# A change to a kernel

A Trainium2 kernel in raw Bass. Each change is traced through the code before it is run; then its result is given, and at the end why.

## The inputs

From the reference program:

~~~python
kernel_name = 'mk_adj_preln_d1_adj_r2_2ffb13'
_drawn_inputs = setup_inputs
def setup_inputs(seed: int=0):
    np.random.seed(seed)
    _w = jnp.asarray
    def _rec_inputs():
        import jax
        import jax.numpy as jnp
        _gk = jax.random.key(seed)
        x = -0.0001538 + 1 * jax.random.normal(jax.random.fold_in(_gk, 1), (64, 128, 384), jnp.float32)
        _a = jax.random.bernoulli(jax.random.fold_in(_gk, 2), 0.125, (64, 128, 128))
        _af = _a.astype(jnp.float32)
        _af = _af * jax.random.uniform(jax.random.fold_in(_gk, 3), (64, 128, 128), jnp.float32, 0.05, 0.999992)
        adj = _af
        return (x, adj)
    x, adj = _rec_inputs()
    def _L0_gnn_setup():
        import jax, jax.numpy as jnp
        import numpy as np
        B, N, D, H = (8, 512, 384, 12)
        HD = D // H
        def _split_heads(x):
            b, n, _ = x.shape
            return x.reshape(b, n, H, HD).transpose(0, 2, 1, 3)
        key = jax.random.key(seed)
        ks = jax.random.split(key, 10)
        input_graph = jax.random.normal(ks[0], (B, N, D), dtype=jnp.float32)
        u = jax.random.uniform(ks[1], (B, N, N), dtype=jnp.float32)
        keep = jax.random.uniform(ks[2], (B, N, N)) < 0.15
        adj = jnp.where(keep, u, 0.0)
        s = 1.0 / np.sqrt(D)
        Wq = jax.random.normal(ks[3], (D, D), dtype=jnp.float32) * s
        bq = jnp.zeros((D,), dtype=jnp.float32)
        Wk = jax.random.normal(ks[4], (D, D), dtype=jnp.float32) * s
        bk = jnp.zeros((D,), dtype=jnp.float32)
        Wv = jax.random.normal(ks[5], (D, D), dtype=jnp.float32) * s
        bv = jnp.zeros((D,), dtype=jnp.float32)
        beta = jnp.asarray(0.1, dtype=jnp.float32)
        return {'input_graph': input_graph, 'adj': adj, 'Wq': Wq, 'bq': bq, 'Wk': Wk, 'bk': bk, 'Wv': Wv, 'bv': bv, 'beta': beta}
    _L0_gnn_all = _L0_gnn_setup()
    _L0_gnn_in = {k: v for k, v in _L0_gnn_all.items() if k in ('Wq', 'bq', 'Wk', 'bk', 'Wv', 'bv', 'beta')}
    del _L0_gnn_all
    return {'x': x, 'adj': adj, 'L0_gnn_Wq': _L0_gnn_in['Wq'], 'L0_gnn_bq': _L0_gnn_in['bq'], 'L0_gnn_Wk': _L0_gnn_in['Wk'], 'L0_gnn_bk': _L0_gnn_in['bk'], 'L0_gnn_Wv': _L0_gnn_in['Wv'], 'L0_gnn_bv': _L0_gnn_in['bv'], 'L0_gnn_beta': _L0_gnn_in['beta']}
def setup_inputs(seed=0):
    import zlib
    import numpy as np
    out = dict(_drawn_inputs(seed))
    spreads = {'L0_gnn_bq': (0.0, 0.8), 'L0_gnn_bk': (0.0, 0.8), 'L0_gnn_bv': (0.0, 0.1)}
    factors = {}
    for name, (base, spread) in spreads.items():
        noise = np.random.default_rng([zlib.crc32(name.encode()), seed]).standard_normal(out[name].shape)
        drawn = base * np.exp(spread * noise) if base else spread * noise
        out[name] = jnp.asarray(drawn.astype(out[name].dtype))
    for name, factor in factors.items():
        out[name] = (out[name] * factor).astype(out[name].dtype)
    return out
~~~

## The kernel

This version passes the check below. Parts that the changes do not touch are left out, as marked.

~~~python
from contextlib import ExitStack
import concourse.bass as bass
from concourse import mybir
F32 = mybir.dt.float32
F32R = mybir.dt.float32r
ALU = mybir.AluOpType
ACT = mybir.ActivationFunctionType
HEADS = 12
GROUP = 4
EPS = 1e-5
MASKED = -9.0e15
LARGEST = 3.4028234663852886e38
TURN = -1.0
MASK_ORDER = [1, 0, 2, 3]
RING = 8
# ... lines 16 to 25 left out
def gnn_attention(nc, x, adj, wq, bq, wk, bk, wv, bv, beta, out):
    B, N, D = x.shape
    HD = D // HEADS
    P = 128
    KC = D // P
    HC = P // HD
    NG = B // GROUP
    SCALE = float(HD) ** -0.5
    assert N == P and D % P == 0 and P % HD == 0 and KC == 3 and HC == 4 and NG == 16
# ... lines 35 to 41 stand in the diff
        def sb(name, shape, dt=F32):
            return ctx.enter_context(nc.sbuf_tensor(name, shape, dt))
        def pb(name, shape):
            return ctx.enter_context(nc.psum_tensor(name, shape, F32))
        def sem(name):
            return ctx.enter_context(nc.semaphore(name))
        w_raw = sb("w_raw", [P, KC, 3 * D])
        w_hi = sb("w_hi", [P, KC, 3 * D], F32R)
        w_lo = sb("w_lo", [P, KC, 3 * D], F32R)
        ident = sb("ident", [P, P])
# ... lines 52 to 54 left out
        bv_rows = sb("bv_rows", [P, D])
# ... lines 56 to 59 left out
        x_ring = sb("x_ring", [P, RING * GROUP * D])
# ... lines 61 to 66 left out
        RUN = 2 * KC * HD
# ... lines 68 to 77 left out
        probs = sb("probs", [P, 2, HC, KC, N])
# ... lines 79 to 86 left out
        probsT = sb("probsT", [P, KC, HC * N])
# ... lines 88 to 95 left out
        PT_ps = pb("PT_ps", [P, 2, 512])
        G_ps = pb("G_ps", [P, 2, 512])
# ... lines 98 to 100 left out
        w_loaded = [sem(f"w_loaded{c}") for c in range(3)]
        bq_loaded, const_loaded = sem("bq_loaded"), sem("const_loaded")
        ident_zeroed, ident_ready = sem("ident_zeroed"), sem("ident_ready")
        consts_set = sem("consts_set")
        w_first = sem("w_first")
        w_hi_ready, w_lo_dve, w_lo_pool = sem("w_hi_ready"), sem("w_lo_dve"), sem("w_lo_pool")
        bq_ready, beta_ready = sem("bq_ready"), sem("beta_ready")
        x_first = [sem(f"x_first{i}") for i in range(GROUP + 3)]
        x_loaded = [sem(f"x_loaded{i}") for i in range(2 * GROUP)]
        adj_loaded = [sem(f"adj_loaded{i}") for i in range(2)]
        bn6_ready, stats_ready, eps_added, rstd_ready = sem("bn6_ready"), sem("stats_ready"), sem("eps_added"), sem("rstd_ready")
        xhat_ready, xhat_by_scalar, shift_ready = sem("xhat_ready"), sem("xhat_by_scalar"), sem("shift_ready")
        hT_in_psum = sem("hT_in_psum")
        rows_written = [sem(f"rows_written{i}") for i in range(2)]
        blocks_moved, hT_ready = [sem(f"blocks_moved{i}") for i in range(2)], sem("hT_ready")
        h_hi_stored, h_lo_stored = sem("h_hi_stored"), sem("h_lo_stored")
        qk_in_psum = sem("qk_in_psum")
        qk_stored = sem("qk_stored")
        mask_ready, bias_ready = sem("mask_ready"), sem("bias_ready")
        v_in_psum, v_stored = sem("v_in_psum"), sem("v_stored")
        scores_in_psum, mask_begun = sem("scores_in_psum"), sem("mask_begun")
        masked_one, masked, masked_four = sem("masked_one"), sem("masked"), sem("masked_four")
        probs_ready = [sem(f"probs_ready{m}") for m in range(KC)]
        probs_rows_written, probs_blocks_moved = sem("probs_rows_written"), [sem(f"probs_blocks_moved{i}") for i in range(2)]
        pT_in_psum = [sem(f"pT_in_psum{m}") for m in range(KC)]
# ... lines 126 to 135 stand in the diff
                self.i, self.off, self.s = i, off, s
                self.static = isinstance(i, int)
                n = 2 * i + off if self.static else FIRST_LOOP
                self.X = n < X_GROUPS
                self.M = X_GROUPS <= n <= NG - 2
                self.T = self.X or self.M
                self.P = 0 <= n <= NG - 1
                self.A = 1 <= n <= NG
                self.E = 0 <= 4 * (n - 1) + s - 1 < B
                self.O = 0 <= 4 * (n - 1) + s - 2 < B
                self.F = self.static and n >= NG
                self.L = self.O and not self.E
# ... lines 148 to 157 stand in the diff
                self.t = self.count(1)
                self.a = self.count(-1)
                self.e = self.a - 1
                self.o = self.a - 2
                if self.static and not self.T:
                    self.t = B
                self.norms, self.act_norms, self.stats = [self.count(2)], ([], [], []), [self.count(2) + 1]
                self.masks, self.parts = [self.count(0)], [s]
                if self.static:
                    if n == -1:
                        self.norms, self.stats = [], [GROUP] if s == GROUP - 1 else []
                    elif n == 0:
# ... lines 170 to 173 left out
                    elif n == 1 and s == 0:
                        self.norms, self.stats, self.masks = [], [12, 13], [3]
                        self.act_norms = [10, 11], [], []
                    elif n == 1 and s == 1:
# ... lines 178 to 192 left out
            def ring(self, d, s):
                half, low = (self.off + d) // 2, (self.off + d) % 2
                return ((self.i + half) % (RING // 2)) * (2 * GROUP * D) + (low * GROUP + s) * D
# ... lines 196 to 199 left out
            def place(self, q):
                if self.static:
                    return q % (2 * GROUP), q % (RING * GROUP) * D
# ... lines 203 to 205 left out
                return (self.par * GROUP + s) % (2 * GROUP), self.ring(2, s) if s < GROUP else self.ring(3, 0)
        def outT_last(m):
            return S_ps[:, m, 0:N]
        def pT_bank(z, m):
# ... lines 210 to 215 stand in the diff
            return isinstance(q, int) and GROUP <= q < 3 * GROUP
        def wait_xhat(eng, q):
            if by_scalar(q):
                eng.wait_ge(xhat_by_scalar, q - GROUP + 1)
            elif isinstance(q, int) and q < GROUP:
# ... lines 221 to 223 left out
        def started(count):
            return not isinstance(count, int) or count > 0
# ... lines 226 to 228 left out
        def hT_bank(z, s):
            return PT_ps[:, s % 2, 0:D] if z.P else S_ps[:, s, 0:D]
        def hT_of(z, s):
            return hT[:, s % 2, :] if z.M else hT_bank(z, s)
        def all_slots(body):
            for n in range(-1, NG + 1):
# ... lines 235 to 253 left out
        def _(sp):
            def load_first(q):
                sp.dma_start(x_ring[:, q * D:(q + 1) * D], x[q, :, :]).then_inc(x_first[q], 16)
            def load_weights(c, w, first, last, landed):
                sp.dma_start(w_raw[:, :, c * D + first:c * D + last], w.rearrange("(k p) n -> p k n", p=P)[:, :, first:last]).then_inc(landed, 16)
# ... lines 259 to 263 left out
            with nc.allow_non_contiguous_dma(reason="bias columns, once"):
                sp.dma_start(bq_raw[:, :], bq.rearrange("(m p) -> p m", p=P)).then_inc(bq_loaded, 16)
            load_first(GROUP + 1)
            load_weights(1, wk, 0, D, w_loaded[1])
            with nc.allow_non_contiguous_dma(reason="bias columns, once"):
                sp.dma_start(bk_col[:, :], bk.rearrange("(m p) -> p m", p=P)).then_inc(const_loaded, 16)
            sp.dma_start(x_ring[:, (GROUP + 2) * D:2 * GROUP * D].rearrange("p (s d) -> p s d", s=GROUP - 2), x_v[:, 1, 2:, :]).then_inc(x_first[GROUP + 2], 16)
            sp.dma_start(bv_rows[:, :], bv.rearrange("(a n) -> a n", a=1).broadcast_to([P, D])).then_inc(const_loaded, 16)
            sp.dma_start(beta_col[:, :], beta.rearrange("(a n) -> a n", a=1).broadcast_to([P, 1])).then_inc(const_loaded, 16)
            load_weights(2, wv, 0, D, w_loaded[2])
            def write_rows(pair):
                sp.dma_start(xhat_rows[pair, :, :], xhat_blocks[:, pair * HC * RUN:(pair + 1) * HC * RUN]).then_inc(rows_written[pair], 16)
            def read_blocks(pair, first, last):
                at = pair * HC * RUN
                for c in range(first, last):
                    came = xhat_rows[pair, :, c * RUN:(c + 1) * RUN].rearrange("(r p) n -> p r n", r=HC)
                    goes = xhat_moved[c * HD:(c + 1) * HD, at:at + HC * RUN].rearrange("p (r n) -> p r n", r=HC)
                    sp.dma_start(goes, came).then_inc(blocks_moved[pair], 16)
            def load_ahead(z):
                if z.T and z.s == 1:
                    if started(z.groups(0)):
                        sp.wait_ge(bias_ready, z.count(0) - 1)
                    sp.dma_start(adj_in[(z.par + 1) % 2][:, :, :],
                                 adj_v[:, bass.ds(z.groups(1), 1), :, :].rearrange("q g s k -> q (g s) k")).then_inc(adj_loaded[(z.par + 1) % 2], 16)
                if not (z.static and z.groups(3) >= NG):
                    if z.s == 0 and not (z.static and z.groups(0) <= 0):
                        sp.wait_ge(stats_ready, z.count(2))
                    for q in LOADS[z.s]:
                        sp.dma_start(x_ring[:, bass.ds(z.ring(3, q), D)],
                                     x_v[:, bass.ds(z.groups(3), 1), q, :].rearrange("t g d -> t (g d)")).then_inc(x_loaded[(z.par + 1) % 2 * GROUP + q], 16)
            def read_probs(z):
                sp.wait_ge(probs_rows_written, 16 * (z.e + 1))
                for c in range(HC):
                    came = probs_rows[(z.s - 1) % 2, :, c * FOUR:(c + 1) * FOUR].rearrange("(r p) n -> p r n", r=HC)
                    goes = probs_moved[c * HD:(c + 1) * HD, (z.s - 1) % 2, :].rearrange("p (r n) -> p r n", r=HC)
                    sp.dma_start(goes, came).then_inc(probs_blocks_moved[(z.s - 1) % 2], 16)
            def read_out(z, first, last):
                half = z.s // 2
                if first == 0:
                    sp.wait_ge(out_rows_written, 16 * z.pairs_written())
                for b in range(first, last):
                    came = out_rows[half, :, b * SIX:(b + 1) * SIX].rearrange("(j p) n -> p j n", j=HC)
                    goes = out_moved[b * HD:(b + 1) * HD, half, :].rearrange("p (j n) -> p j n", j=HC)
                    sp.dma_start(goes, came).then_inc(out_blocks_moved[half], 16)
            def write_probs(z):
                sp.wait_ge(probs_ready[0], z.a + 1)
                sp.dma_start(probs_rows[z.s % 2, :, :], probs_blocks[:, :]).then_inc(probs_rows_written, 16)
            def slot(z):
                first = z.static and z.groups(0) == 0
                begin = z.static and z.groups(0) == 1
                if first:
                    load_ahead(z)
                if begin:
                    if z.s == 0:
                        write_probs(z)
                        read_blocks(0, 0, HC)
# ... lines 320 to 326 stand in the diff
                if z.M and z.s == 0:
                    wait_xhat(sp, z.count(1) + GROUP - 1)
                    write_rows(1)
                if out_here:
                    read_out(z, 0, 1)
                if xhat_here and z.s == GROUP - 1:
                    sp.wait_ge(rows_written[0], 16 * z.groups(1))
                    if not first:
                        read_blocks(0, 0, 2)
                if z.M and z.s == 1:
                    sp.wait_ge(rows_written[1], 16 * z.groups(0))
                    read_blocks(1, 0, 2)
                if z.R and not begin:
                    read_probs(z)
                if out_here:
# ... lines 342 to 346 left out
                if z.W and z.s % 2 == 1:
                    half = 1 - z.s // 2
                    sp.wait_ge(outT_stored, z.o + 1)
                    sp.dma_start(out_rows[half, :, :], out_blocks[half]).then_inc(out_rows_written, 16)
# ... lines 351 to 357 stand in the diff
                    load_ahead(z)
                if z.L:
                    for m in range(KC):
                        sp.wait_ge(third_ready, m + 1)
                        sp.dma_start(out[z.o, :, m * P:(m + 1) * P], y[:, GROUP - 1, m * P:(m + 1) * P]).then_inc(out_written[GROUP - 1], 16)
            slots(sp, slot)
            for place in range(GROUP):
                sp.wait_ge(out_written[place], 16 * (NG if place < GROUP - 1 else NG + KC - 1))
        @block.gpsimd
        def _(pool):
            nc.gpsimd.memset(minus_half[:, :], -0.5).then_inc(consts_set, 1)
            nc.gpsimd.memset(eps_col[:, :], EPS).then_inc(consts_set, 1)
            nc.gpsimd.memset(ident[:, :], 0.0).then_inc(ident_zeroed, 1)
            pool.wait_ge(ident_zeroed, 1)
            nc.gpsimd.affine_select(out=ident[:, :], in_=ident[:, :], compare_op=ALU.not_equal, fill=1.0, base=0,
                                    pattern=[[-1, P]], channel_multiplier=1).then_inc(ident_ready, 1)
            pool.wait_ge(consts_set, 2)
            def deviation(q, s):
                pool.wait_ge(stats_ready, q + 1)
                nc.gpsimd.tensor_tensor(var_eps[:, s:s + 1], meanvar[:, s, 1:2], eps_col[:, :], ALU.add).then_inc(eps_added, 1)
# ... lines 378 to 390 left out
            def quotient(z, d):
                pool.wait_ge(rinv_ready, z.o + 1 - d)
                back = z.s - 2 - d
                place, half = back % GROUP, back // 2 % 2
                pool.wait_ge(out_blocks_moved[half], 16 * HC * (z.written(d) + 1))
                came = out_moved[:, half, :].rearrange("p (j s n) -> p s j n", j=HC, s=2)[:, z.s % 2 ^ d % 2, :, :].rearrange("p j (m d) -> p j m d", m=KC)
                if started(z.written(d)):
                    pool.wait_ge(out_written[place], 16 * z.written(d))
                nc.gpsimd.tensor_tensor(y[:, place, :].rearrange("p (j m d) -> p j m d", j=HC, m=KC), came,
                                        rinv[:, place, :].rearrange("p (j m) -> p j m", m=KC).unsqueeze(3).broadcast_to([P, HC, KC, HD]),
                                        ALU.mult).then_inc(moved_normalised, 1)
            def slot(z):
                if z.static and z.T and not z.P and z.s == 0:
# ... lines 404 to 408 left out
                for d in z.moved + z.turned:
                    back = z.s - 2 - d
                    at = z.ring(back // GROUP - 1, back % GROUP)
                    if d in z.moved:
                        quotient(z, d)
                        pool.wait_ge(moved_normalised, z.o + 1 - d)
# ... lines 415 to 421 stand in the diff
                        weights_low(KC + z.s)
            slots(pool, slot)
        @block.scalar
        def _(act):
            split = iter(SPLIT_ORDER)
            def weights_high():
                part = next(split)
                act.wait_ge(w_loaded[part // KC] if part else w_first, 16)
# ... lines 430 to 437 stand in the diff
                    act.wait_ge(masked, z.e + 1)
                    if started(z.e - 1):
                        act.wait_ge(rinv_ready, z.e - 1)
                for j in range(HC):
# ... lines 442 to 448 stand in the diff
                else:
                    act.wait_ge(masked, z.a + 1)
                if started(z.a - 1):
                    act.wait_ge(rinv_ready, z.a - 1)
# ... lines 453 to 456 left out
                for j in range(HC):
                    last = nc.scalar.activation(blocks[:, j, :, :], probs[:, a, j, 0, :].rearrange("p (c e) -> p c e", c=HC), ACT.Exp,
                                                bias=negmax[:, a, j * KC:j * KC + 1], scale=TURN, accum_out=rowsum[:, a, j:j + 1])
                last.then_inc(probs_ready[0], 1)
            def store_probsT(z, m):
                act.wait_ge(pT_in_psum[m], transposed(z, m))
# ... lines 463 to 468 stand in the diff
                    act.wait_ge(scores_in_psum, z.count(-1) - z.s)
                if u < KC:
                    nc.scalar.activation(qk[z.par][:, u, :], G_ps[:, u % 2, :], ACT.Identity, bias=bq_scaled[:, u:u + 1],
                                         scale=TURN * SCALE).then_inc(qk_stored, 1)
                else:
                    nc.scalar.activation(qk[z.par][:, u, :], G_ps[:, u % 2, :], ACT.Identity,
                                         bias=bk_col[:, u - KC:u - KC + 1]).then_inc(qk_stored, 1)
            def normalise(z, q):
                s, at = z.place(q)
                act.wait_ge(shift_ready, q - GROUP + 1)
                if q < 2 * GROUP:
                    act.wait_ge(hT_in_psum, q - 3)
                    goes, came = xhat[:, s % GROUP, :], x_ring[:, at:at + D]
                else:
                    goes, came = blocks_of(xhat_blocks, s % GROUP), x_ring[:, at:at + D].rearrange("p (k c e) -> p c k e", k=KC, c=HC)
                nc.scalar.activation(goes, came, ACT.Identity, bias=shift[:, s:s + 1], scale=rstd[:, s:s + 1]).then_inc(xhat_by_scalar, 1)
            def high_part(z, s):
# ... lines 486 to 489 left out
                if z.A:
                    act.wait_ge(v_in_psum, z.a - z.s + (s + 1))
                nc.scalar.activation(h_hi[(z.par + 1) % 2][:, :, s * N:(s + 1) * N],
                                     hT_of(z, s).rearrange("p (k t) -> p k t", k=KC), ACT.Relu).then_inc(h_hi_stored, 1)
            def slot(z):
                if z.L:
                    act.wait_ge(third_pv, KC)
                    nc.scalar.copy(outT[:, (KC - 1) * N:], outT_last(KC - 1)).then_inc(third_outT[KC - 1], 1)
                for q in z.act_norms[0]:
                    normalise(z, q)
                if z.T and not z.P:
                    high_part(z, z.s)
# ... lines 502 to 517 stand in the diff
                for q in z.act_norms[1]:
                    normalise(z, q)
                if z.Q:
                    exponentials_ahead(z)
                if z.X and z.P and z.between:
                    high_part(z, z.s)
# ... lines 524 to 535 stand in the diff
                if z.X and z.P and not z.between:
                    high_part(z, z.s)
                for q in z.act_norms[2]:
                    normalise(z, q)
                if z.static and z.T and not z.P and z.s == 1:
                    weights_high()
                if z.static and z.T and not z.P and z.s == GROUP - 1:
# ... lines 543 to 546 left out
                if z.static and z.P and z.groups(0) == 0 and z.s < GROUP - 1:
# ... lines 548 to 553 left out
        def _(dve):
# ... lines 555 to 558 left out
            def moments(q, at, s):
                nc.vector.bn_stats(bn6[:, s, :], x_ring[:, bass.ds(at, D)]).then_inc(bn6_ready, 1)
# ... lines 561 to 563 left out
            def normalise(z, q):
                s, at = z.place(q)
# ... lines 566 to 583 left out
            def mask_terms(q):
                par, place = q // GROUP % 2, q % GROUP
# ... lines 586 to 589 left out
                nc.vector.tensor_scalar(mask_term[:, :], adj_in[par][:, place, :], 0.0, TURN * MASKED, ALU.is_le, ALU.mult).then_inc(mask_ready, 1)
            def mask_bias(q):
                par, place = q // GROUP % 2, q % GROUP
# ... lines 593 to 597 left out
                nc.vector.scalar_tensor_tensor(out=bias[par][:, place, :], in0=adj_in[par][:, place, :], scalar=beta_turned[:, 0:1],
                                               in1=mask_term[:, :], op0=ALU.mult, op1=ALU.add).then_inc(bias_ready, 1)
            def store_outT(z):
                dve.wait_ge(pv_done, z.o + 1)
                if z.W:
                    if z.s % 2 == 0 and started(z.pairs_written() - 1):
                        dve.wait_ge(out_rows_written, 16 * (z.pairs_written() - 1))
                    nc.vector.transpose(out_blocks[1 - z.s // 2].rearrange("p (b s m d) -> p s m b d", b=HC, s=2, m=KC)[:, z.s % 2, :, :, :],
                                        outT_ps.rearrange("p (m b e) -> p m b e", m=KC, b=HC)).then_inc(outT_stored, 1)
                    return
                if z.o > FIRST_F:
# ... lines 609 to 620 stand in the diff
                dve.wait_ge(bias_ready, z.a + 1)
                if started(z.a - 1):
                    dve.wait_ge(pT_in_psum[2], z.a - 1)
                dve.wait_ge(scores_in_psum, z.a + 1).then_inc(mask_begun, 1)
                def one(j, m):
                    return nc.vector.tensor_tensor_reduce(probs[:, a, j, m, :], S_ps[:, j, m * N:(m + 1) * N], bias[(z.par + 1) % 2][:, z.s, :],
                                                          1.0, LARGEST, ALU.add, ALU.min, negmax[:, a, j * KC + m:j * KC + m + 1])
                if z.first_a:
                    for j in MASK_ORDER:
                        last = one(j, 0)
                    last.then_inc(masked_four, 1)
                for j, signal in zip(MASK_ORDER, (masked_one, None, None, masked)):
                    for m in range(1 if z.first_a else 0, KC):
                        last = one(j, m)
                    if signal is not None:
                        last.then_inc(signal, 1)
            def quotient(z):
                dve.wait_ge(rinv_ready, z.o + 1)
                dve.wait_ge(out_in_psum, z.o - FIRST_F + 1)
                place = (z.s - 2) % GROUP
                if started(z.written(0)):
                    dve.wait_ge(out_written[place], 16 * z.written(0))
                nc.vector.tensor_tensor(y[:, place, :].rearrange("p (h d) -> p h d", d=HD), out_ps.rearrange("p (h d) -> p h d", d=HD),
                                        rinv[:, place, :].unsqueeze(2).broadcast_to([P, HEADS, HD]), ALU.mult).then_inc(normalised, 1)
            def add_bv(z):
                dve.wait_ge(v_in_psum, z.a + 1)
                if started(z.a - 1):
                    dve.wait_ge(pv_done, z.a - 1)
                nc.vector.tensor_tensor(v[:, z.s % 2, :], v_ps, bv_rows[:, :], ALU.add).then_inc(v_stored, 1)
            def store_probsT(z, m):
                dve.wait_ge(pT_in_psum[m], transposed(z, m))
                dve.wait_ge(pv_done, z.e)
                nc.vector.tensor_copy(probsT[:, m, :], pT_bank(z, m)).then_inc(pT_stored[m], 1)
            def transpose_probs(z):
                dve.wait_ge(probs_blocks_moved[(z.s - 1) % 2], 64 * (z.moved_before() + 1))
                if started(z.e):
                    dve.wait_ge(pv_done, z.e)
                nc.vector.transpose(probsT[:, 0, :].rearrange("p (j r e) -> p r j e", j=HC, r=HC),
                                    probs_moved[:, (z.s - 1) % 2, :].rearrange("p (r j e) -> p r j e", r=HC, j=HC)).then_inc(pT_stored[0], 1)
            def last_output(z):
                reciprocals(z)
                dve.wait_ge(out_in_psum, z.o - FIRST_F)
                for m in range(KC - 1):
                    dve.wait_ge(third_pv, m + 1)
                    nc.vector.tensor_copy(outT[:, m * N:(m + 1) * N], outT_last(m)).then_inc(third_outT[m], 1)
                dve.wait_ge(out_written[GROUP - 1], 16 * z.written(0))
                dve.wait_ge(rinv_ready, z.o + 1)
                x_last = x_ring[:, z.place(z.o)[1]:z.place(z.o)[1] + D]
                for m in range(KC):
                    cols, hs = slice(m * P, (m + 1) * P), slice(m * HC, (m + 1) * HC)
                    dve.wait_ge(third_out, m + 1)
                    nc.vector.tensor_tensor(y[:, GROUP - 1, cols].rearrange("p (h d) -> p h d", d=HD), outT_last(m).rearrange("p (h d) -> p h d", d=HD),
                                            rinv[:, GROUP - 1, hs].unsqueeze(2).broadcast_to([P, HC, HD]), ALU.mult).then_inc(third_normalised, 1)
                    dve.wait_ge(third_normalised, m + 1)
                    nc.vector.tensor_tensor(y[:, GROUP - 1, cols], y[:, GROUP - 1, cols], x_last[:, cols], ALU.add).then_inc(third_ready, 1)
            def slot(z):
                if z.static and z.T and not z.P:
                    if z.s == 0:
                        for q in range(GROUP):
                            dve.wait_ge(x_first[q], 16)
                            moments(q, q * D, q)
                            statistics(q, q)
                            if q > 0:
                                normalise(z, q - 1)
                        low_part(z, 0)
                        normalise(z, GROUP - 1)
                        weights_low(0)
# ... lines 688 to 693 stand in the diff
                    mask(z)
                if z.O:
                    store_outT(z)
                if z.M:
                    for p in z.parts:
                        transpose_blocks(z, p)
                for q in z.norms:
# ... lines 701 to 719 stand in the diff
                if first and 0 < z.s < GROUP - 1:
                    weights_low(2 * KC + z.s - 1)
                values_here = z.A and z.P and not z.closing and not z.first_a
                for n, q in enumerate(z.stats):
                    s, at = z.place(q)
                    if q <= GROUP + 2:
                        dve.wait_ge(x_first[q], 16)
                    elif q >= 2 * GROUP:
                        dve.wait_ge(x_loaded[q % (2 * GROUP)], 16 * (q // (2 * GROUP)))
                    moments(q, at, s)
# ... lines 730 to 759 left out
        def _(pe):
# ... lines 761 to 764 left out
            def project(z, u, first, last):
                pairs = [t for k in range(KC) for t in terms(z.par, k, slice(u * P, (u + 1) * P), slice(0, GROUP * N))]
                if first == 0:
# ... lines 768 to 771 left out
                    elif z.static and z.groups(0) == 0:
# ... lines 773 to 775 left out
                for n in range(first, last):
                    mm = nc.tensor.matmul(G_ps[:, u % 2, :], pairs[n][0], pairs[n][1], start=(n == 0), stop=(n == len(pairs) - 1))
                if last == len(pairs):
                    mm.then_inc(qk_in_psum, 1)
            def scores(z):
                if started(z.a):
                    pe.wait_ge(masked, z.a)
                    pe.wait_ge(v_stored, z.a)
                ts = slice(z.s * N, (z.s + 1) * N)
                qk_a = qk[(z.par + 1) % 2]
                for m in range(KC):
                    if z.s == 0 and m != 1:
                        pe.wait_ge(qk_stored, z.units(m // 2 - 1))
                    for j in range(HC):
                        rs = slice(j * HD, (j + 1) * HD)
                        last = nc.tensor.matmul(S_ps[:, j, m * N:(m + 1) * N], qk_a[rs, m, ts], qk_a[rs, KC + m, ts],
                                                start=True, stop=True, tile_position=(j * HD, 0))
# ... lines 793 to 801 stand in the diff
                        h = j * KC + m if z.W else m * HC + j
                        last = nc.tensor.matmul(outT_ps[j * HD:(j + 1) * HD, m * N:(m + 1) * N], v[:, z.s % 2, h * HD:(h + 1) * HD],
                                                probsT[:, h // HC, h % HC * N:(h % HC + 1) * N], start=True, stop=True, tile_position=(0, j * HD))
                last.then_inc(pv_done, 1)
            def transpose_probs(z, m):
                pe.wait_ge(probs_ready[m], z.e + 1)
                if z.F:
                    pe.wait_ge(pT_stored[1 if z.e == B - GROUP and m == 0 else m], z.e)
                elif m == 1 and started(z.e):
                    pe.wait_ge(pT_stored[1], z.e)
                elif m == 2 and started(z.e):
                    pe.wait_ge(outT_stored, z.e)
                for j in range(HC):
                    last = nc.tensor.transpose(pT_bank(z, m)[:, j * N:(j + 1) * N], probs[:, (z.s - 1) % 2, j, m, :], ident[:, :])
                last.then_inc(pT_in_psum[m], 1)
            def transpose_out(z):
                pe.wait_ge(outT_stored, z.o + 1)
                for m in range(KC):
                    last = nc.tensor.transpose(out_ps[:, m * N:(m + 1) * N], outT[:, m * N:(m + 1) * N], ident[:, :])
                last.then_inc(out_in_psum, 1)
            def values(z):
                pe.wait_ge(masked_one, z.a + 1)
                if z.static and z.a == 0:
                    pe.wait_ge(w_lo_dve, 1 + KC)
                pairs = [(hh, ww) for k in range(KC)
                         for ww, hh in terms((z.par + 1) % 2, k, slice(2 * D, 3 * D), slice(z.s * N, (z.s + 1) * N))]
                for n, (hh, ww) in enumerate(pairs):
                    last = nc.tensor.matmul(v_ps, hh, ww, start=(n == 0), stop=(n == len(pairs) - 1))
                last.then_inc(v_in_psum, 1)
            def transpose_xhat(z):
# ... lines 832 to 834 left out
                for k in range(KC):
                    last = nc.tensor.transpose(hT_bank(z, z.s)[:, k * N:(k + 1) * N], xhat[:, z.s, k * P:(k + 1) * P], ident[:, :])
                last.then_inc(hT_in_psum, 1)
# ... lines 838 to 853 stand in the diff
            def slot(z):
                if z.L:
                    last_output(z)
                    return
# ... lines 858 to 870 stand in the diff
                    warm(WARM[z.s])
                    transpose_xhat(z)
                    if z.s == GROUP - 1:
                        warm(WARM[GROUP])
                if z.A:
                    scores(z)
                if z.O:
                    probs_times_v(z)
# ... lines 879 to 886 left out
                if z.A:
                    values(z)
# ... lines 889 to 916 left out
~~~

## The check

Each version is built for the chip and then run in the instruction-level simulator with its race detector on. The run must end, and the outputs must be finite and agree with the reference within bounds. A version can fail by a data race, a semaphore race, a deadlock, NaN or inf, wrong values, a read of memory that it has not written, or a refusal by the build. The simulator fills memory that was never written with NaN and refuses most reads of bytes that still belong to an earlier tile.

## Change 1, to the kernel above

~~~diff
--- before.py
+++ after.py
@@ -35,7 +35,7 @@
     FIRST_LOOP, LAST_LOOP = 4, NG - 5
     ACT_LOOP, PE_LOOP = (2, NG - 3), (2, NG - 1)
     X_GROUPS = 1
-    FIRST_F = B - GROUP - 2
+    FIRST_F = B - GROUP
     x_v = x.rearrange("(g s) t d -> t g s d", s=GROUP)
     adj_v = adj.rearrange("(g s) q k -> q g s k", s=GROUP)
     with ExitStack() as ctx:
@@ -126,10 +126,11 @@
         pT_stored = [sem(f"pT_stored{m}") for m in range(KC)]
         pv_done, outT_stored, out_in_psum = sem("pv_done"), sem("outT_stored"), sem("out_in_psum")
         out_rows_written, out_blocks_moved = sem("out_rows_written"), [sem(f"out_blocks_moved{i}") for i in range(2)]
-        rinv_ready, y_ready = sem("rinv_ready"), sem("y_ready")
+        rinv_ready, y_ready, turned_ready = sem("rinv_ready"), sem("y_ready"), sem("turned_ready")
         moved_normalised, normalised = sem("moved_normalised"), sem("normalised")
         third_pv, third_outT, third_out = sem("third_pv"), [sem(f"third_outT{m}") for m in range(KC)], sem("third_out")
         third_normalised, third_ready = sem("third_normalised"), sem("third_ready")
+        last_exp, last_pT, last_stored = sem("last_exp"), sem("last_pT"), sem("last_stored")
         out_written = [sem(f"out_written{i}") for i in range(GROUP)]
         class Slot:
             def __init__(self, i, off, s):
@@ -148,10 +149,13 @@
                 self.first_f = first_f = n == NG and s == 0
                 self.R = self.E and (first_f or not self.F)
                 self.Q = self.A and self.P
-                self.W = self.O and not self.F
-                self.moved = [3] * (4 * (n - 1) + s - 5 >= 0 and (first_f or not self.F)) + [2, 1] * first_f
-                self.pairs_before = 4 * (n - 1) + s - 2 > 0
-                self.turned = [0] * (self.F and self.O and not self.L)
+                self.W = self.O and 4 * (n - 1) + s - 2 < FIRST_F
+                self.moved = [3] * (4 * (n - 1) + s - 5 >= 0 and (first_f or not self.F))
+                if n == NG and s % 2 == 1:
+                    self.moved = [3, 2]
+                self.back = self.O and s % 2 == 0 and 0 < 4 * (n - 1) + s - 2 <= FIRST_F
+                self.turned = [0] * (self.O and not self.W and not self.L)
+                self.before_f = self.static and n == NG - 1 and s == GROUP - 1
                 self.between = s >= 2
                 self.closing = self.P and s == GROUP - 1
                 self.par = off % 2
@@ -210,6 +214,8 @@
             if z.F:
                 return (PT_ps[:, 0, :], G_ps[:, 0, :], G_ps[:, 1, :])[m]
             return PT_ps[:, m - 1, :]
+        def last_four(z, m):
+            return z.F and not z.A and m == KC - 1
         def transposed(z, m):
             return z.e + 1 - (B - GROUP if m == 0 else 0)
         def by_scalar(q):
@@ -320,7 +326,7 @@
                     else:
                         read_probs(z)
                 xhat_here = not (z.static and not 0 <= z.groups(0) <= NG - 3)
-                out_here = z.W and z.s % 2 == 0 and z.pairs_before or z.first_f
+                out_here = z.back
                 if xhat_here and z.s == 2:
                     wait_xhat(sp, z.count(2) - 1)
                     write_rows(0)
@@ -351,7 +357,10 @@
                 if z.Q and not (begin and z.s == 0):
                     write_probs(z)
                 for d in z.moved + z.turned:
-                    sp.wait_ge(y_ready, z.o + 1 - d)
+                    if d in z.moved:
+                        sp.wait_ge(y_ready, z.o + 1 - d)
+                    else:
+                        sp.wait_ge(turned_ready, z.o + 1 - FIRST_F)
                     place = (z.s - 2 - d) % GROUP
                     sp.dma_start(out[bass.ds(z.o - d, 1), :, :].rearrange("b t d -> t (b d)"), y[:, place, :]).then_inc(out_written[place], 16)
                 if not first:
@@ -415,7 +424,8 @@
                     else:
                         pool.wait_ge(normalised, z.o + 1 - FIRST_F)
                     place = back % GROUP
-                    nc.gpsimd.tensor_tensor(y[:, place, :], y[:, place, :], x_ring[:, bass.ds(at, D)], ALU.add).then_inc(y_ready, 1)
+                    nc.gpsimd.tensor_tensor(y[:, place, :], y[:, place, :], x_ring[:, bass.ds(at, D)],
+                                            ALU.add).then_inc(y_ready if d in z.moved else turned_ready, 1)
                 for n, q in enumerate(z.stats):
                     deviation(q, z.place(q)[0])
                     if n == 0 and z.static and z.P and z.groups(0) == 0 and z.s < GROUP - 1:
@@ -430,8 +440,8 @@
                 ws = slice(part * P, (part + 1) * P)
                 nc.scalar.copy(w_hi[:, :, ws], w_raw[:, :, ws]).then_inc(w_hi_ready, 1)
             weights_high()
-            def exponentials(z, m):
-                e = (z.s - 1) % 2
+            def exponentials(z, m, ahead=0):
+                e = (z.s - 1 + ahead) % 2
                 if z.static and z.e == 0 and m == 1:
                     act.wait_ge(masked, 1)
                 if m == 0:
@@ -442,7 +452,10 @@
                     p = probs[:, e, j, m, :]
                     last = nc.scalar.activation(p, p, ACT.Exp, bias=negmax[:, e, j * KC + m:j * KC + m + 1], scale=TURN,
                                                 accum_out=rowsum[:, e, m * HC + j:m * HC + j + 1])
-                last.then_inc(probs_ready[m], 1)
+                    if last_four(z, m):
+                        last.then_inc(last_exp, 1)
+                if not last_four(z, m):
+                    last.then_inc(probs_ready[m], 1)
             def exponentials_ahead(z):
                 if z.first_a:
                     act.wait_ge(masked_four, 1)
@@ -463,6 +476,12 @@
                 if (z.F or m == 1) and started(z.e):
                     act.wait_ge(pv_done, z.e)
                 nc.scalar.copy(probsT[:, m, :], pT_bank(z, m)).then_inc(pT_stored[m], 1)
+            def store_last_four(z):
+                act.wait_ge(pv_done, z.e)
+                for half in range(2):
+                    cols = slice(half * 2 * N, (half + 1) * 2 * N)
+                    act.wait_ge(last_pT, half + 1)
+                    nc.scalar.copy(probsT[:, KC - 1, cols], pT_bank(z, KC - 1)[:, cols]).then_inc(last_stored, 1)
             def store_qk(z, u):
                 act.wait_ge(qk_in_psum, z.units(u + 1))
                 if started(z.count(-1) - z.s):
@@ -502,16 +521,17 @@
                 if z.E:
                     if not z.R:
                         exponentials(z, 0)
-                    exponentials(z, 1)
-                    if z.A and not z.R:
-                        store_probsT(z, 0)
+                    if not z.first_f:
+                        exponentials(z, 1)
                 if z.P:
                     for u in STORE_0[z.s]:
                         store_qk(z, u)
                 if z.E:
                     exponentials(z, 2)
                     if z.F and not z.A:
-                        store_probsT(z, 2)
+                        store_last_four(z)
+                    elif z.F and not z.R:
+                        store_probsT(z, 0)
                 if z.P:
                     for u in STORE_1[z.s]:
                         store_qk(z, u)
@@ -524,12 +544,15 @@
                 if z.P:
                     for u in STORE_Q[z.s]:
                         store_qk(z, u)
+                if z.before_f:
+                    exponentials(z, 1, ahead=1)
                 if z.M:
                     for s in z.parts:
                         high_part(z, s)
                 if z.R:
                     store_probsT(z, 1)
-                    store_probsT(z, 2)
+                    if not z.F:
+                        store_probsT(z, 2)
                 if z.P:
                     for u in STORE_2[z.s]:
                         store_qk(z, u)
@@ -609,12 +632,12 @@
                     dve.wait_ge(out_in_psum, z.o - FIRST_F)
                 nc.vector.tensor_copy(outT[:, :], outT_ps).then_inc(outT_stored, 1)
             def reciprocals(z):
-                dve.wait_ge(probs_ready[2], z.o + 1)
-                if not z.F or z.o < FIRST_F + GROUP:
-                    if started(z.o - 3):
-                        dve.wait_ge(moved_normalised, z.o - 3)
+                if z.L:
+                    dve.wait_ge(last_exp, HC)
                 else:
-                    dve.wait_ge(normalised, z.o - 3 - FIRST_F)
+                    dve.wait_ge(probs_ready[2], z.o + 1)
+                if started(z.o - 3):
+                    dve.wait_ge(moved_normalised, z.o - 3)
                 nc.vector.reciprocal(rinv[:, (z.s - 2) % GROUP, :], rowsum[:, z.s % 2, :]).then_inc(rinv_ready, 1)
             def mask(z):
                 a = z.s % 2
@@ -688,6 +711,13 @@
                 if z.L:
                     last_output(z)
                     return
+                if z.F and not z.A:
+                    store_probsT(z, 0)
+                    store_outT(z)
+                    reciprocals(z)
+                    store_probsT(z, 1)
+                    quotient(z)
+                    return
                 if z.O and not z.F:
                     reciprocals(z)
                 if z.A:
@@ -701,19 +731,14 @@
                     normalise(z, q)
                 if z.first_a:
                     add_bv(z)
-                if z.F and z.O:
+                if z.F and z.A:
                     reciprocals(z)
-                if z.F and z.A:
                     add_bv(z)
-                if z.F and z.A:
-                    quotient(z)
+                    if not z.W:
+                        quotient(z)
                     if not z.R:
                         store_probsT(z, 1)
-                        store_probsT(z, 2)
-                elif z.F:
-                    store_probsT(z, 0)
-                    store_probsT(z, 1)
-                    quotient(z)
+                    store_probsT(z, 2)
                 if z.T and not z.P and z.s > 0:
                     low_part(z, z.s)
                 first = z.static and z.groups(0) == 0
@@ -793,9 +818,14 @@
                 last.then_inc(scores_in_psum, 1)
             def probs_times_v(z):
                 pe.wait_ge(v_stored, z.o + 1)
-                if z.F and z.o > FIRST_F:
-                    pe.wait_ge(normalised, z.o - FIRST_F)
+                if z.F:
+                    if z.o > FIRST_F:
+                        pe.wait_ge(normalised, z.o - FIRST_F)
+                    else:
+                        pe.wait_ge(outT_stored, z.o)
                 pe.wait_ge(pT_stored[0], z.o + 1)
+                if z.F:
+                    pe.wait_ge(pT_stored[1], z.o + 1)
                 pe.wait_ge(pT_stored[2], z.o + 1)
                 for m in range(KC):
                     for j in range(HC):
@@ -838,16 +868,36 @@
             def warm(count):
                 for _ in range(count):
                     nc.tensor.matmul(G_ps[:, 1, 0:P], ident[:, :], ident[:, :], start=True, stop=True)
+            def third_times_v(m, heads):
+                for j in heads:
+                    h = m * HC + j
+                    last = nc.tensor.matmul(outT_last(m)[j * HD:(j + 1) * HD, :], v[:, (B - 1) % 2, h * HD:(h + 1) * HD],
+                                            probsT[:, m, j * N:(j + 1) * N], start=True, stop=True, tile_position=(0, j * HD))
+                return last
+            def transpose_last_four(z, heads):
+                for j in heads:
+                    pe.wait_ge(last_exp, j + 1)
+                    if j == 0:
+                        pe.wait_ge(pT_stored[KC - 1], z.e)
+                    last = nc.tensor.transpose(pT_bank(z, KC - 1)[:, j * N:(j + 1) * N], probs[:, (z.s - 1) % 2, j, KC - 1, :], ident[:, :])
+                last.then_inc(last_pT, 1)
+            def last_probs(z):
+                transpose_probs(z, 0)
+                probs_times_v(z)
+                transpose_probs(z, 1)
+                transpose_last_four(z, (0, 1))
+                transpose_out(z)
+                pe.wait_ge(v_stored, z.e + 1)
+                pe.wait_ge(pT_stored[0], z.e + 1)
+                third_times_v(0, range(HC)).then_inc(third_pv, 1)
+                transpose_last_four(z, (2, 3))
+                pe.wait_ge(pT_stored[1], z.e + 1)
+                third_times_v(1, range(HC)).then_inc(third_pv, 1)
             def last_output(z):
-                pe.wait_ge(v_stored, z.o + 1)
-                pe.wait_ge(normalised, z.o - FIRST_F)
-                for m in range(KC):
-                    pe.wait_ge(pT_stored[m], z.o + 1)
-                    for j in range(HC):
-                        h = m * HC + j
-                        last = nc.tensor.matmul(outT_last(m)[j * HD:(j + 1) * HD, :], v[:, z.s % 2, h * HD:(h + 1) * HD],
-                                                probsT[:, m, j * N:(j + 1) * N], start=True, stop=True, tile_position=(0, j * HD))
-                    last.then_inc(third_pv, 1)
+                pe.wait_ge(last_stored, 1)
+                third_times_v(KC - 1, (0, 1))
+                pe.wait_ge(last_stored, 2)
+                third_times_v(KC - 1, (2, 3)).then_inc(third_pv, 1)
                 for m in range(KC):
                     pe.wait_ge(third_outT[m], 1)
                     nc.tensor.transpose(outT_last(m), outT[:, m * N:(m + 1) * N], ident[:, :]).then_inc(third_out, 1)
@@ -858,13 +908,16 @@
                 if z.F:
                     if z.A:
                         scores(z)
+                    if not z.A:
+                        last_probs(z)
+                        return
                     probs_times_v(z)
                     if not z.R:
                         transpose_probs(z, 0)
-                    if z.A:
-                        values(z)
+                    values(z)
                     transpose_probs(z, 1)
-                    transpose_out(z)
+                    if not z.W:
+                        transpose_out(z)
                     transpose_probs(z, 2)
                     return
                 if z.X and not z.P:
~~~

### Trace

1. The diff, in order.
- `FIRST_F` goes from 58 to 60.
- New semaphores: `turned_ready`, `last_exp`, `last_pT`, `last_stored`.
- `Slot` changes `W`, `moved`, `back`, `turned` and `before_f`.
- `last_four` is added.
- SP: `out_here` becomes `z.back`, and turned outputs wait on `turned_ready`.
- Pool: the last add signals `y_ready` or `turned_ready`.
- ACT: `exponentials` takes `ahead` and signals each head for the last four. `store_last_four` copies `G_ps[:, 1, :]` in halves. Stores of `probsT` are redistributed.
- DVE: `reciprocals` waits change, a branch for F and not A is added, and store order changes.
- PE: `probs_times_v` waits change. `third_times_v`, `transpose_last_four` and `last_probs` are added.

2. Slot numbers. The counters are a = 4(n-1)+s, e = a-1 and o = a-2. At n=16, s=0..3, o is 58, 59, 60, 61 and e is 59..62. The slot with e=63, o=62 has F and not A. The L slot has o=63. The enumerating lines are left out, but the conditions E, O and L fit n=17, s=0 and 1.

3. Does each output have exactly one path? `W` holds for o<60. `moved` gives 55 at s=0, 56 and 57 at s=1, nothing at s=2, and 58 and 59 at s=3. `turned` gives 60, 61, 62, and L gives 63. For s=3, d=3: back=-2, place 2, half 1, selector `1 ^ 1`=0, ring(-2, 2), which is group 14. For d=2: back=-1, place 3, selector 1. Items 58 and 59 were stored with `z.s % 2` 0 and 1. All 64 are covered once.

4. Is pair 58/59 moved in time? SP writes rows at s=1 after `outT_stored` reaches 60, into half 1. `back` holds at s=2 because o=60<=60, and `read_out` uses half 1. It replaces 54/55 in `out_moved`; at s=1 SP already waited `y_ready` 58, so those readers are done. The bodies of `written` and `pairs_written`, and the rest of the second `out_here` block, are left out. The callers need 14 earlier writes for 56..59, consistent with their old use.

5. Signal counts. `y_ready` ends at 60, in order. `turned_ready` is awaited at 1, 2, 3 for o=60, 61, 62, matching `z.o + 1 - FIRST_F`. `rinv` reuse needs `moved_normalised` at o-3: 57 for o=60 (item 56, Pool s=1), 59 for o=62 (item 58, Pool s=3), 60 for o=63. Each producer precedes without a cycle. y place 2 for o=62 needs item 58 sent, which SP issues at s=3.

6. `before_f`: does ACT exponentiate unmasked data? At n=15, s=3 the index is (3-1+1)%2=1, the parity of a=59. `exponentials(m=1)` has no wait of its own, but `exponentials_ahead` earlier in that slot waits `masked` 60 and `rinv_ready` 58 (o=57, same `rowsum` parity). `probs_ready[1]` becomes 59, then 60, and n=16, s=0 skips m=1. The count stays right and the question closes.

7. `outT_ps` at the tail. For o=58, 59, 60 PE waits `outT_stored` o, and for 61 and 62 `normalised` 1 and 2. `out_in_psum` is incremented for 60, 61, 62, and `last_output` waits 3. The previous value is consumed before each overwrite.

8. Mixed incrementers. `pT_stored[2]` passes from ACT (59) to DVE (60): PE waits 59 before the transpose that releases DVE. `pT_stored[1]`: ACT makes 60, DVE makes 61, and PE waits 60 between. `pT_stored[0]`: DVE makes 60; ACT makes 61 only after `pv_done` 60, itself behind `pT_stored[0]` 60. At 64, PE waited 63. Increments are ordered.

9. The e=63 slot, looking for a cycle. PE transposes m=0, runs pv(62), transposes m=1, transposes heads 0 and 1 of m=2, then waits `outT_stored` 63. DVE stores m=0 after `pv_done` 63, then stores outT. ACT finishes its exponentials before waiting on `pv_done`, and it starts with `rinv_ready` 62 from n=16. `third_pv` receives three increments. No engine waits in a ring.

10. Can ACT read a bank of PSUM that PE is writing? `pT_bank(z, 2)` under F is `G_ps[:, 1, :]`. `G_ps` is [P, 2, 512] fp32, so this is one 2 KiB bank. PE: `transpose_last_four(z, (0, 1))` fills columns 0..255 and increments `last_pT` to 1. ACT: `act.wait_ge(last_pT, half + 1)` with half=0 passes at 1 and copies columns 0..255. PE later runs `transpose_last_four(z, (2, 3))` into columns 256..511 of the same bank, all 128 partitions in both.

11. Does a wait separate them? Before the second transposes PE waits `outT_stored` 63, `v_stored` 64 and `pT_stored[0]` 64 (all DVE), then `last_exp` 3 and 4. ACT issues those increments in `exponentials`, before `store_last_four`, so they precede the copy and do not confirm it. `last_stored` 1 is awaited only in `last_output`, after both transposes. In the other direction ACT's first copy waits only `pv_done` 63 and `last_pT` 1. Nothing orders the pair. In time they can sit together too: `last_exp` 4 can release PE just as ACT reaches its first copy. The only way they separate is luck of DVE's progress.

12. Is disjointness of columns enough? The Trainium skill's page "PSUM — Partial Sum Buffer" says a TensorE write and a ScalarE read of one bank and quadrant at once collide even on disjoint columns, and that guarding goes by bank and quadrant. The second copy half waits `last_pT` 2 and is safe. DVE stores of `PT_ps[:, 0, :]` and `G_ps[:, 0, :]`, and the third products in separate `S_ps` banks, are guarded by bank.

13. Weighing. Routing, counts and handoffs close on the printed lines, and no deadlock or wrong index appears. The one open pair is the PE transposes of heads 2 and 3 against ACT's first half copy in `G_ps` bank 1. A bank conflict is forecast; the reservation is that the bytes are disjoint, so a detector that goes by bytes alone would let it through.

Verdict before the run: it fails with a data race (chance of passing: 22 in 100).

### Result

The version failed with a data race.

~~~text
PsumBankConflict: PSUM bank conflict (core 0): PE WRITE(G_ps) and the earlier Activation READ(G_ps) both use PSUM bank 7, partitions 0-31, and nothing orders them: the earlier instruction is Activation instruction #1069 and engine PE is only synchronized with Activation instructions through #1067.
Prior Instruction I-2229 : ACT TensorCopy wait:S[last_pT]>=1 out=[dt.float32@probsT_set+1024:[[1536, 128], [1, 256]]] in=[dt.float32@G_ps_set+512:[[1024, 128], [1, 256]]]  update:S[last_stored]++1
Current Instruction I-6100 :  PE Matmult wait:S[last_exp]>=3 out=[dt.float32@G_ps_set+768:[[1024, 128], [1, 128]]] in=[dt.float32@ident_set:[[128, 128], [1, 128]], dt.float32@probs_set+2560:[[3072, 128], [1, 128]]] start_tensor_calc=True stop_tensor_calc=True is_transpose=True tile_size=(128, 128) tile_position=(0, 0) 
~~~

## Trying a fix

Steps 10 to 12 found it: Activation #1069 is the first half copy from `G_ps`, bank 7, and PE, awaiting `last_exp` 3, knows Activation only through #1067. A repair can make PE await `last_stored` 1 before heads 2 and 3; other printed bank handoffs have such waits.

~~~diff
--- before.py
+++ after.py
@@ -891,4 +891,5 @@
                 pe.wait_ge(pT_stored[0], z.e + 1)
                 third_times_v(0, range(HC)).then_inc(third_pv, 1)
+                pe.wait_ge(last_stored, 1)
                 transpose_last_four(z, (2, 3))
                 pe.wait_ge(pT_stored[1], z.e + 1)
~~~

The first copy now completes before PE writes the bank again, and the second copy still waits `last_pT` 2. No ring arises: the first copy needs only `pv_done` 63 and `last_pT` 1, both given earlier by PE. The second `last_stored` increment follows the first on ACT, so the repeated wait for 1 stays sound. The remaining risk is a later tail fault in left-out bank aliases, hidden by this first message. Chance of passing: 86 in 100.

The patched version passed the check.

The pass confirms that PE's wait for `last_stored` 1 closes the reported conflict and that no further fault shows in the check; the patched version was not run on a chip. It cures the fault and keeps the split stores. Given up is the overlap of ACT's first copy with the transposes of heads 2 and 3, and `third_times_v(1, range(HC))` stands behind the same wait.

## Why change 1 failed

The deciding rule is ordering by bank and quadrant, from the Trainium skill's PSUM page; a semaphore that ACT raises before its copy does not confirm that copy. Before the change PE transposed all four heads before `pT_in_psum[2]` released ACT's one copy, and no later printed PE write went to that bank.

A chip could be harmed too: the page measured a TensorE write against a ScalarE read of one bank and quadrant raising `PSUM_COLLISION`, with wrong data for the reader. This kernel on a chip: not run.

The trace in hindsight. Steps 10 and 11 decided it, naming the pair that the message reports. Step 12 supplied the rule.

Step 11 is false in its words "The only way they separate is luck of DVE's progress": the pair separates by timing of PE, ACT and DVE together, since `last_exp` 3 and 4 come from ACT and the `last_pT` handoff from PE.

The result settles step 13's reservation about a detector that goes by bytes: the checker reported a pair whose columns are disjoint, naming the bank and partitions 0-31. Steps 2 and 4 rested on left-out lines, the slot enumeration and the bodies of `written` and `pairs_written`. The trace named no second fault, and the patched version showed none in the check.

To carry over. When a PSUM handoff is split into halves so that one engine reads the first while PE writes the second, check that the halves lie in different banks or in different 32-partition quadrants, or that PE waits, directly or through another engine, on the reader's completion; a semaphore the reader's engine raised before the read does not count.
